# A change to a kernel

A Trainium2 kernel in raw Bass. Each change is traced through the code before it is run; then its result is given, and at the end why.

## The inputs

The reference program's inputs, by name, type and shape:

~~~text
x: float32 [32, 128, 128]
ctx_1024: float32 [32, 77, 128]
mask_SxS2_ik0: int32 [128, 77]
L0_xattn_Wq: float32 [128, 1024]
L0_xattn_bq: float32 [1024]
L0_xattn_Wk: float32 [128, 1024]
L0_xattn_bk: float32 [1024]
L0_xattn_Wv: float32 [128, 1024]
L0_xattn_bv: float32 [1024]
L0_xattn_Wo: float32 [1024, 128]
L0_xattn_bo: float32 [128]
L0_ffn_gate_w: float32 [8, 128]
L0_ffn_gate_up_w: float32 [8, 1024, 128]
L0_ffn_down_w: float32 [8, 128, 512]
L1_xattn_Wq: float32 [128, 128]
L1_xattn_bq: float32 [128]
L1_xattn_Wk: float32 [128, 128]
L1_xattn_bk: float32 [128]
L1_xattn_Wv: float32 [128, 128]
L1_xattn_bv: float32 [128]
L1_xattn_Wo: float32 [128, 128]
L1_xattn_bo: float32 [128]
L1_ffn_router_w: float32 [16, 128]
L1_ffn_gate_up_proj: float32 [16, 128, 256]
L1_ffn_down_proj: float32 [16, 128, 128]
L1_ffn_shared_gate_w: float32 [512, 128]
L1_ffn_shared_up_w: float32 [512, 128]
L1_ffn_shared_down_w: float32 [128, 512]
~~~

## The kernel

This version passes the check below. Parts that the changes do not touch are left out, as marked.

~~~python
from contextlib import ExitStack
import concourse.bass as bass
from concourse import mybir
F32 = mybir.dt.float32
I32 = mybir.dt.int32
ALU = mybir.AluOpType
ACT = mybir.ActivationFunctionType
AX_X = mybir.AxisListType.X
P = 128
NB = 32
SK = 77
D = 128
PAIRS = NB // 2
NH = 16
# ... lines 15 to 18 left out
NE1 = 16
SF = 512
# ... lines 21 to 28 stand in the diff
    stats, mv, v, h, y, t = scratch
    for k in range(n):
# ... lines 31 to 50 left out
    for wait in before_write:
        dve.wait_ge(*wait)
# ... lines 53 to 80 stand in the diff
        self.th_ready, self.th_done = sem("th_ready"), sem("th_done")
        self.y_ready, self.y_done = sem("y_ready"), sem("y_done")
def build(nc, a, out, stages="ABCD"):
    with ExitStack() as ctx:
        def sb(name, shape, dt=F32):
            return ctx.enter_context(nc.sbuf_tensor(name, shape, dt))
        def sem(name):
            return ctx.enter_context(nc.semaphore(name))
        ps = ctx.enter_context(nc.psum_tensor("ps", [P, 8, 512], F32))
        x_res = sb("x_res", [P, NB, D])
        ctxT = sb("ctxT", [P, NB * SK])
        ident = sb("ident", [P, P])
# ... lines 93 to 100 left out
        xh = sb("xh", [P, 2, D])
        xhT = sb("xhT", [P, 2 * P])
        qT = sb("qT", [P, C0, 2 * P])
        kbd = sb("kbd", [P, 2, C0, 2 * SK])
        vv = sb("vv", [SK, 2, C0 * P])
        sc = sb("sc", [P, 2, NH * SK])
# ... lines 107 to 111 left out
        xf = sb("xf", [P, 2, D])
        xfT = sb("xfT", [P, P])
# ... lines 114 to 132 stand in the diff
        ne_small = sb("ne_small", [P, 4, NH])
        w1 = sb("w1", [P, 4, D])
# ... lines 135 to 147 left out
        o1T = qT[:, 3, 0:P]
        xs = qT[:, 4, 0:2 * P].rearrange("p (s d) -> p s d", s=2)
# ... lines 150 to 170 stand in the diff
        kz = sem("kbd_zeroed")
        cp_ready = sem("cpair_ready")
# ... lines 173 to 181 left out
        xf_done, xf_stored = sem("xf_done"), [sem("xf_stored0"), sem("xf_stored1")]
        rt_ready, rt_done = sem("rt_ready"), sem("rt_done")
        rl_ready, rl_done = sem("rl_ready"), sem("rl_done")
        out_done = sem("out_done")
        ld_moe0 = sem("ld_moe0")
        ones_set = sem("ones_set")
        order_set = sem("order_set")
# ... lines 189 to 194 stand in the diff
            "xh", "xt", "xt_moved", "q", "q_moved", "k", "k_moved", "k_masked", "v", "v_moved", "v_spread", "s", "masked", "max", "sub",
            "exp", "sum", "rinv", "p", "t", "pt", "ot", "ot_moved", "wo", "wo_part", "x", "xf", "rt", "rt_moved", "rt_kept", "rl",
            "rl_moved", "top", "top_exp", "score", "xs")}
        xs_stored = [sem("xs_stored0"), sem("xs_stored1")]
        sh = {k: sem("sh_" + k) for k in ("gate", "up", "act", "h", "down", "added")}
        y1_loaded, final_done = [sem(f"y1_loaded{g}") for g in range(NB // GROUP)], sem("final_done")
        block = ctx.enter_context(nc.Block())
        @block.sync
        def _(sp):
# ... lines 204 to 223 left out
            sp.dma_start(bv1[:, :], a["bv1"].rearrange("(o n) -> o n", o=1).broadcast_to([SK, D])).then_inc(ld_small, 16)
            sp.dma_start(bo1[:, :], a["bo1"].rearrange("(o n) -> o n", o=1).broadcast_to([P, D])).then_inc(ld_small, 16)
# ... lines 226 to 274 stand in the diff
            def normalise(b, s):
                pool.wait_ge(rinv_done, b + 1)
                p = sc[:, s, :].rearrange("p (h k) -> p h k", h=NH)
                nc.gpsimd.tensor_tensor(p, p, rinv[:, s, :].unsqueeze(2).broadcast_to([P, NH, SK]), ALU.mult).then_inc(p_done, 1)
# ... lines 279 to 281 left out
            with pool.Fori(0, PAIRS - 1) as i:
                pool.wait_ge(v_ready, 4 * i + 4)
                copy_contexts(i + 1)
# ... lines 285 to 323 stand in the diff
                pool.wait_ge(c["k_moved"], i + 1)
                if not (isinstance(b, int) and b < 2):
# ... lines 326 to 337 left out
            def normalise1(b, s):
                pool.wait_ge(c["rinv"], b + 1)
                p = sc[:, s, :].rearrange("p (h k) -> p h k", h=NH)
                nc.gpsimd.tensor_tensor(p, p, rinv[:, s, :].unsqueeze(2).broadcast_to([P, NH, SK]), ALU.mult).then_inc(c["p"], 1)
# ... lines 342 to 347 stand in the diff
            pool.wait_ge(ld_small, 16 * SMALL_LOADS)
# ... lines 349 to 357 stand in the diff
                if not last:
# ... lines 359 to 364 stand in the diff
                keep_xT(b0)
                if not last:
                    mask_keys(b1 + 2, i + 1, 1)
                    normalise1(b0 + 2, 0)
                    spread_values(b1 + 2, 1)
# ... lines 370 to 381 stand in the diff
                act.wait_ge(xt_ready, i + 1)
                nc.scalar.copy(xhT[:, :], ps[:, 5, 0:2 * P]).then_inc(xt_done, 1)
# ... lines 384 to 404 left out
            def body(i, first=False, last=False):
# ... lines 406 to 438 left out
            body(0, first=True)
# ... lines 440 to 486 stand in the diff
                    nc.scalar.copy(dst, src).then_inc(done, 1)
# ... lines 488 to 519 left out
            def body1(i, first=False, last=False):
# ... lines 521 to 561 left out
            body1(0, first=True)
# ... lines 563 to 569 stand in the diff
                    act.wait_ge(sh["gate"], 4 * g + k + 1)
                    if not (isinstance(g, int) and g == 0 and k < 2):
# ... lines 572 to 578 stand in the diff
            def norm_inputs(i):
                free = () if isinstance(i, int) and i == 0 else ((xt_ready, i),)
                rows = [x_res[:, bass.ds(2 * i + s, 1), :].rearrange("p o d -> p (o d)") for s in range(2)]
                layernorm(dve, rows, [xh[:, s, :] for s in range(2)], ln_a, free).then_inc(xh_done, 1)
            def move_k(i):
                for n, (c0, c1, bank) in enumerate(((0, 3, 7), (3, 6, 5), (6, 8, 6))):
                    dve.wait_ge(k_ready, 3 * i + n + 1)
                    m = c1 - c0
                    for half in range(2):
                        lo = 64 * half
                        for s in range(2):
                            src = ps[lo:lo + 64, bank, 0:m * 2 * SK].rearrange("p (c s k) -> p c s k", c=m, s=2)[:, :, s, :]
                            last = nc.vector.tensor_tensor(kbd[lo:lo + 64, s, c0:c1, half * SK:(half + 1) * SK], src,
# ... lines 592 to 625 left out
            def residual_and_norm(i, s):
# ... lines 627 to 629 left out
                dve.wait_ge(wo_ready, b + 1)
# ... lines 631 to 637 stand in the diff
                subtract_max(b1, 1)
                if not last:
                    norm_inputs(i + 1)
                move_oT(b0, 0)
                sums(b1, 1)
                move_oT(b0, 1)
                residual_and_norm(i, 0)
                if not last:
                    move_k(i + 1)
                    move_v(b0 + 2, 0, (7, 5))
                    subtract_max(b0 + 2, 0)
                move_oT(b1, 0)
                if not last:
                    sums(b0 + 2, 0)
                move_oT(b1, 1)
                residual_and_norm(i, 1)
                if not last:
                    move_v(b1 + 2, 1, (5, 6))
# ... lines 656 to 670 left out
            def route(L, logits, first_expert):
                ne, nt, n = L.ne, L.tiles, NB * L.ne
                count = [0]
                def then(ins):
                    count[0] += 1
                    ins.then_inc(L.step, 1)
                    dve.wait_ge(L.step, count[0])
# ... lines 678 to 684 left out
                incl, pos = grid(L.slots + 2), grid(L.slots + 1)
# ... lines 686 to 703 left out
                if L.slots == 2:
# ... lines 705 to 711 left out
                    then(nc.vector.tensor_tensor(e2, z, p2, ALU.add))
                    then(nc.vector.reciprocal(e2, e2))
# ... lines 714 to 720 stand in the diff
                fill, begin, end = (ne_small[:, k, 0:ne] for k in range(3))
                then(nc.vector.tensor_tensor(pos, incl, totals, ALU.subtract))
                then(nc.vector.tensor_scalar(rt_int[:, 0:ne], incl[:, NB - 1, :], (P - 1) / 2, 1.0 / P, ALU.add, ALU.mult))
                then(nc.vector.tensor_copy(fill, rt_int[:, 0:ne]))
                then(nc.vector.tensor_tensor_scan(end, ones[:, 0:ne], fill, 0.0, ALU.mult, ALU.add))
# ... lines 726 to 797 stand in the diff
            nc.vector.tensor_scalar(ne_small[:, 3, :], iota[:, 0:NH], -1.0, float(NE0), ALU.mult, ALU.add).then_inc(order_set, 1)
# ... lines 799 to 805 stand in the diff
                row = x_res[:, bass.ds(b, 1), :].rearrange("p o d -> p (o d)")
                dve.wait_ge(yin_loaded[s], 32 * (i + 1))
                nc.vector.scalar_tensor_tensor(out=row, in0=yin[:, s, 0, :], scalar=topw[:, 0, bass.ds(b, 1)], in1=row,
                                               op0=ALU.mult, op1=ALU.add).then_inc(comb_part, 1)
# ... lines 810 to 814 left out
            def norm_inputs1(i):
# ... lines 816 to 818 left out
                free = () if isinstance(i, int) and i == 0 else ((c["xt"], i),)
                layernorm(dve, [row_of(2 * i + s) for s in range(2)], [xh[:, s, :] for s in range(2)], ln_a, free).then_inc(c["xh"], 1)
            def subtract_max1(b, s):
# ... lines 822 to 825 left out
                for k, n in enumerate((6, 6, 4)):
                    last = nc.vector.tensor_tensor(d[:, 6 * k:6 * k + n, :], ps[:, k, 0:n * SK].rearrange("p (h k) -> p h k", h=n),
# ... lines 828 to 838 left out
            def residual_and_norm1(i, s):
# ... lines 840 to 846 left out
                free = () if isinstance(i, int) and i == 0 else ((c["rt"], b - 1),)
# ... lines 848 to 860 left out
                nc.vector.tensor_scalar(xs[:, s, :], xf[:, s, :], score[:, 3:4], None, ALU.mult).then_inc(c["xs"], 1)
            def body1(i, first=False, last=False):
                b0, b1_ = 2 * i, 2 * i + 1
                subtract_max1(b1_, 1)
                if not last:
                    norm_inputs1(i + 1)
                sums1(b1_, 1)
                if not first:
                    top_logit(b0 - 1)
                    scale_rows(i - 1, 1)
                residual_and_norm1(i, 0)
                if not last:
                    subtract_max1(b0 + 2, 0)
                    sums1(b0 + 2, 0)
                top_logit(b0)
                scale_rows(i, 0)
                residual_and_norm1(i, 1)
                if last:
                    top_logit(b1_)
                    scale_rows(i, 1)
# ... lines 881 to 901 left out
            dve.wait_ge(c["t"], 4 * NB)
# ... lines 903 to 910 stand in the diff
                    dve.wait_ge(sh["act"], 4 * g + k + 1)
                    dve.wait_ge(sh["up"], 4 * g + k + 1)
                    if k == 0 and not (isinstance(g, int) and g == 0):
                        dve.wait_ge(sh["down"], g)
                    nc.vector.tensor_tensor(shared_h[:, k, :], ps[:, 2 * s + 1, :], shared_gate[:, s, :], ALU.mult).then_inc(sh["h"], 1)
# ... lines 916 to 929 stand in the diff
            def transpose_inputs(i):
# ... lines 931 to 1012 left out
            def body(i, first=False, last=False):
# ... lines 1014 to 1050 left out
            with pe.Fori(1, PAIRS - 1) as i:
                body(i)
            body(PAIRS - 1, last=True)
# ... lines 1054 to 1135 stand in the diff
                pe.wait_ge(c["xh"], i + 1)
# ... lines 1137 to 1196 left out
            def body1(i, first=False, last=False):
# ... lines 1198 to 1233 left out
            body1(0, first=True)
            with pe.Fori(1, PAIRS - 1) as i:
# ... lines 1236 to 1244 stand in the diff
                    s = k % 2
                    if not (isinstance(g, int) and g == 0 and k < 2):
                        pe.wait_ge(sh["h"], 4 * g + k - 1)
                    nc.tensor.matmul(ps[:, 2 * s, :], shg[:, k * P:(k + 1) * P], rows, start=True, stop=True).then_inc(sh["gate"], 1)
                    nc.tensor.matmul(ps[:, 2 * s + 1, :], shu[:, k * P:(k + 1) * P], rows, start=True, stop=True).then_inc(sh["up"], 1)
                pe.wait_ge(sh["h"], 4 * g + 4)
                if not (isinstance(g, int) and g == 0):
                    pe.wait_ge(sh["added"], g)
                for t in range(GROUP):
                    for k in range(4):
# ... lines 1255 to 1271 stand in the diff
    return {
        "x": d["x"], "ctxT": np.ascontiguousarray(d["ctx_1024"].reshape(-1, D).T), "ident": np.eye(P, dtype=np.float32),
# ... lines 1274 to 1298 left out
~~~

## The check

Each version is built for the chip and then run in the instruction-level simulator with its race detector on. The run must end, and the outputs must be finite and agree with the reference within bounds. A version can fail by a data race, a semaphore race, a deadlock, NaN or inf, wrong values, a read of memory that it has not written, or a refusal by the build. The simulator fills memory that was never written with NaN and refuses most reads of bytes that still belong to an earlier tile.

## Change 1, to the kernel above

~~~diff
--- before.py
+++ after.py
@@ -21,8 +21,10 @@
 GROUP = 4
 EPS = 1e-5
 SMALL_LOADS = 11
+TURN = 8
+HALF = TURN // 2
+EARLY = 5
 RSQRT_MAGIC = float(0x5F3759DF)
-BF16 = mybir.dt.bfloat16
 TB = 3
 def layernorm(dve, srcs, dsts, scratch, before_write=()):
     n = len(srcs)
@@ -53,28 +55,27 @@
     for k in range(n):
         last = dve.tensor_scalar(dsts[k], srcs[k], mv[:, k, 0:1], y[:, k:k + 1], ALU.subtract, ALU.mult)
     return last
+def past(j, n):
+    return not isinstance(j, int) or j >= n
 class Experts:
     def __init__(self, nc, ctx, name, ne, slots, width):
         self.ne, self.slots, self.width = ne, slots, width
         self.rows = slots * NB * P
         self.tiles = self.rows // P + ne
-        assert self.tiles % 2 == 0 and self.rows < 2 ** 24
+        assert self.tiles % TURN == 0 and self.tiles * P < 2 ** 24
         def sem(what):
             return ctx.enter_context(nc.semaphore(f"{name}_{what}"))
         def sb(what, shape, dt=F32):
             return ctx.enter_context(nc.sbuf_tensor(f"{name}_{what}", shape, dt))
         self.step = sem("route_step")
-        self.mask_ready, self.rank_ready, self.place_ready = sem("mask_ready"), sem("rank_ready"), sem("place_ready")
-        self.hot_ready, self.hot_used = sem("hot_ready"), sem("hot_used")
-        self.list_ready = sem("list_ready")
-        self.place_col = sb("place_col", [P, slots * NB])
-        self.place_tile = sb("place_tile", [P, slots * NB])
-        self.row_list = sb("row_list", [P, self.tiles], I32)
+        self.mask_ready, self.rank_ready = sem("mask_ready"), sem("rank_ready")
+        self.place_ready, self.tiles_ready = sem("place_ready"), sem("tiles_ready")
+        self.zero_filled, self.rows_placed = sem("zero_filled"), sem("rows_placed")
+        self.place = sb("place", [P, slots * NB], I32)
         self.up_at = sb("up_at", [P, self.tiles], I32)
         self.down_at = sb("down_at", [P, self.tiles], I32)
         self.rows_loaded = [sem(f"rows_loaded{s}") for s in range(2)]
         self.rows_stored = [sem(f"rows_stored{s}") for s in range(2)]
-        self.idx_in, self.idx_out = sem("idx_in"), sem("idx_out")
         self.tx_ready, self.tx_done = sem("tx_ready"), sem("tx_done")
         self.gate_ready, self.up_ready = sem("gate_ready"), sem("up_ready")
         self.act_done, self.h_done = sem("act_done"), sem("h_done")
@@ -114,19 +115,17 @@
         logits0 = sb("logits0", [P, NB, NE0])
         ln_a = (sb("lna_st", [P, 2, 6]), sb("lna_mv", [P, 2, 2]), *(sb(f"lna_{k}", [P, 2]) for k in "vhyt"))
         ln_f = (sb("lnf_st", [P, 1, 6]), sb("lnf_mv", [P, 1, 2]), *(sb(f"lnf_{k}", [P, 1]) for k in "vhyt"))
-        xrows = nc.dram_tensor("xrows", (2 * NB * P, D), F32, kind="Internal").ap()
-        yrows = nc.dram_tensor("yrows", (2 * NB * P, D), F32, kind="Internal").ap()
         L0 = Experts(nc, ctx, "l0", NE0, 2, 512)
+        rows_all = sb("rows_all", [P, NB, D])
+        zeros = sb("zeros", [P, D])
+        xrows = nc.dram_tensor("xrows", (L0.tiles * P, D), F32, kind="Internal").ap()
+        yrows = nc.dram_tensor("yrows", (L0.tiles * P, D), F32, kind="Internal").ap()
         gu0 = sb("gu0", [P, NE0 * 1024])
         dn0 = sb("dn0", [P, NE0 * 512])
-        consts = sb("consts", [P, 2 * P + 2 * 2 * NB])
+        consts = sb("consts", [P, 2 * P])
         iota, tri = consts[:, 0:P], consts[:, P:2 * P]
-        row_parts = consts[:, 2 * P:]
         ones = sb("ones", [P, P])
-        hot_col = sb("hot_col", [P, 2, P], BF16)
-        hot_tile = sb("hot_tile", [P, 2, 2, L0.tiles], BF16)
-        idx_in = sb("idx_in_slot", [P, 2], I32)
-        idx_out = sb("idx_out_slot", [P, 2], I32)
+        pair_place = sb("pair_place", [P, 2, 2], I32)
         topw = sb("topw", [P, 2, NB])
         rt_small = sb("rt_small", [P, 6, 2 * NB])
         rt_int = sb("rt_int", [P, 2 * NB], I32)
@@ -150,21 +149,22 @@
         score = sb("score", [P, 4])
         logits1 = sb("logits1", [P, NB, NE1])
         xT_all = w0[:, :, :].rearrange("p a n -> p (a n)")
-        gu1 = gu0[:, 4096:4096 + NE1 * 2 * D]
+        y1 = gu0[:, 0:NB * D].rearrange("p (b d) -> p b d", d=D)
+        gu1 = gu0[:, NB * D:NB * D + NE1 * 2 * D]
         dn1 = dn0[:, 0:NE1 * D]
         shg, shu, shd = (dn0[:, 2048 + k * SF:2048 + (k + 1) * SF] for k in range(3))
         shared_gate = sb("shared_gate", [P, 2, 512])
         shared_h = qT[:, :, :].rearrange("p c q -> p (c q)").rearrange("p (c n) -> p c n", c=4)
-        xrows1 = nc.dram_tensor("xrows1", (NB * P, D), F32, kind="Internal").ap()
-        yrows1 = nc.dram_tensor("yrows1", (NB * P, D), F32, kind="Internal").ap()
         L1 = Experts(nc, ctx, "l1", NE1, 1, D)
-        xg = xh
+        xrows1 = nc.dram_tensor("xrows1", (L1.tiles * P, D), F32, kind="Internal").ap()
+        yrows1 = nc.dram_tensor("yrows1", (L1.tiles * P, D), F32, kind="Internal").ap()
+        r_scratch = sc[:, :, :].rearrange("p s n -> p (s n)")
+        xg = r_scratch[:, 0:TURN * D].rearrange("p (t d) -> p t d", d=D)
+        ysb = r_scratch[:, TURN * D:2 * TURN * D].rearrange("p (t d) -> p t d", d=D)
         xgT = qT[:, 0:1, :].rearrange("p a (s q) -> p (a s) q", s=2)
         gact = qT[:, 2:6, :].rearrange("p (s a) n -> p s (a n)", s=2)
         hmul = kbd[:, 0, :, :].rearrange("p c n -> p (c n)")[:, 0:1024].rearrange("p (s n) -> p s n", s=2)
         hT = kbd[:, 1, :, :].rearrange("p c n -> p (c n)")[:, 0:1024].rearrange("p (s n) -> p s n", s=2)
-        ysb = xf
-        r_scratch = sc[:, :, :].rearrange("p s n -> p (s n)")
         hold_mask = sb("hold_mask", [P, NB * NH])
         yin = oT[:, 0:4, :].rearrange("p (s k) d -> p s k d", s=2)
         ld = {k: sem("ld_" + k) for k in ("x", "ctx", "id", "wq", "wk", "wv", "wo", "gw")}
@@ -189,6 +189,7 @@
         w_sub, w_exp = sem("w_sub"), sem("w_exp")
         yin_loaded = [sem(f"yin_loaded{s}") for s in range(2)]
         comb_part, comb_done = sem("comb_part"), sem("comb_done")
+        zeros_set, pair_place_ready = sem("zeros_set"), sem("pair_place_ready")
         ld_small, ld_moe1 = sem("ld_small"), sem("ld_moe1")
         mask_step, v1z = sem("mask_step"), sem("v1m_zeroed")
         c = {k: sem("c_" + k) for k in (
@@ -226,49 +227,55 @@
             sp.dma_start(gw1[:, :], a["gw1"]).then_inc(ld_small, 16)
             sp.dma_start(head_rows[:, :], a["head_rows"]).then_inc(ld_small, 16)
             sp.dma_start(mask_in[:, :], a["mask"]).then_inc(ld_small, 16)
+            sp.wait_ge(zeros_set, 1)
+            for L, rows in ((L0, xrows), (L1, xrows1)):
+                sp.dma_start(rows.rearrange("(t p) d -> p t d", p=P),
+                             zeros[:, :].unsqueeze(1).broadcast_to([P, L.tiles, D])).then_inc(L.zero_filled, 16)
             with sp.Fori(0, PAIRS) as i:
                 for s in range(2):
                     sp.wait_ge(xf_done, 2 * i + s + 1)
-                    for slot in range(2):
-                        sp.dma_start(xrows[bass.ds((2 * i + s) * P + slot * NB * P, P), :], xf[:, s, :]).then_inc(xf_stored[s], 16)
-            for s in range(2):
-                sp.wait_ge(L0.rows_stored[s], 16 * L0.tiles // 2)
-            def load_expert_rows(i, s):
-                for k in range(2):
-                    sp.dma_start(yin[:, s, k, :], yrows[bass.ds((2 * i + s) * P + k * NB * P, P), :]).then_inc(yin_loaded[s], 16)
-            def store_scaled_rows(i, s):
-                sp.wait_ge(c["xs"], 2 * i + s + 1)
-                sp.dma_start(xrows1[bass.ds((2 * i + s) * P, P), :], xs[:, s, :]).then_inc(xs_stored[s], 16)
-            for s in range(2):
-                load_expert_rows(0, s)
+                    sp.dma_start(rows_all[:, bass.ds(2 * i + s, 1), :], xf[:, s:s + 1, :]).then_inc(xf_stored[s], 16)
+            def move_tiles(L, xrows, yrows):
+                def tiles_of(rows, g):
+                    return rows[bass.ds(g * HALF * P, HALF * P), :].rearrange("(t p) d -> p t d", p=P)
+                def load(g, h):
+                    sp.dma_start(xg[:, h * HALF:(h + 1) * HALF, :], tiles_of(xrows, g)).then_inc(L.rows_loaded[h], 16)
+                def body(i, last=False):
+                    for h in range(2):
+                        g = 2 * i + h
+                        if not last:
+                            sp.wait_ge(L.tx_ready, HALF * (g + 1))
+                            load(g + 2, h)
+                        sp.wait_ge(L.y_done, HALF * (g + 1))
+                        sp.dma_start(tiles_of(yrows, g), ysb[:, h * HALF:(h + 1) * HALF, :]).then_inc(L.rows_stored[h], 16)
+                sp.wait_ge(L.tiles_ready, 1)
+                sp.wait_ge(L.rows_placed, 16 * L.slots * NB)
+                load(0, 0)
+                load(1, 1)
+                with sp.Fori(0, L.tiles // TURN - 1) as i:
+                    body(i)
+                body(L.tiles // TURN - 1, last=True)
+                for h in range(2):
+                    sp.wait_ge(L.rows_stored[h], 16 * L.tiles // TURN)
+            move_tiles(L0, xrows, yrows)
             sp.dma_start(gu1, a["gu1"]).then_inc(ld_moe1, 16)
             sp.dma_start(dn1, a["dn1"]).then_inc(ld_moe1, 16)
             for weights, name in ((shg, "shg"), (shu, "shu"), (shd, "shd")):
                 sp.dma_start(weights, a[name]).then_inc(ld_moe1, 16)
-            for s in range(2):
-                sp.wait_ge(comb_done, s + 1)
-                load_expert_rows(1, s)
-            with sp.Fori(2, PAIRS) as i:
+            with sp.Fori(0, PAIRS) as i:
                 for s in range(2):
-                    sp.wait_ge(comb_done, 2 * i + s - 1)
-                    load_expert_rows(i, s)
-                for s in range(2):
-                    store_scaled_rows(i - 2, s)
-            for i in (PAIRS - 2, PAIRS - 1):
-                for s in range(2):
-                    store_scaled_rows(i, s)
-            for s in range(2):
-                sp.wait_ge(L1.rows_stored[s], 16 * L1.tiles // 2)
-            y1 = yrows1.rearrange("(b p) d -> p b d", p=P)
+                    sp.wait_ge(c["xs"], 2 * i + s + 1)
+                    sp.dma_start(rows_all[:, bass.ds(2 * i + s, 1), :], xs[:, s:s + 1, :]).then_inc(xs_stored[s], 16)
+            move_tiles(L1, xrows1, yrows1)
             for g in range(NB // GROUP):
-                sp.dma_start(gu0[:, g * GROUP * D:(g + 1) * GROUP * D].rearrange("p (b d) -> p b d", d=D),
-                             y1[:, g * GROUP:(g + 1) * GROUP, :]).then_inc(y1_loaded[g], 16)
-            sp.wait_ge(final_done, NB // GROUP)
-            sp.dma_start(out.rearrange("b s d -> s b d"), x_res[:, :, :]).then_inc(out_done, 16)
-            sp.wait_ge(out_done, 16)
+                sp.wait_ge(final_done, g + 1)
+                sp.dma_start(out[g * GROUP:(g + 1) * GROUP].rearrange("b s d -> s b d"),
+                             x_res[:, g * GROUP:(g + 1) * GROUP, :]).then_inc(out_done, 16)
+            sp.wait_ge(out_done, 16 * NB // GROUP)
         @block.gpsimd
         def _(pool):
             nc.gpsimd.memset(kbd[:, :, :, :], 0.0).then_inc(kz, 1)
+            nc.gpsimd.memset(zeros[:, :], 0.0).then_inc(zeros_set, 1)
             nc.gpsimd.memset(ones[:, :], 1.0).then_inc(ones_set, 1)
             def copy_contexts(i):
                 nc.gpsimd.tensor_copy(cpair[:, :], ctxT[:, bass.ds(i * 2 * SK, 2 * SK)]).then_inc(cp_ready, 1)
@@ -285,39 +292,15 @@
                 normalise(2 * i + 1, 1)
                 normalise(2 * i + 2, 0)
             normalise(NB - 1, 1)
-            def move_rows(L, xrows, yrows):
-                def fetch(i, s):
-                    j = 2 * i + s
-                    nc.gpsimd.tensor_copy(idx_in[:, s:s + 1], L.row_list[:, bass.ds(j, 1)]).then_inc(L.idx_in, 1)
-                    pool.wait_ge(L.idx_in, j + 1)
-                    nc.gpsimd.indirect_dma_start(xg[:, s, :], None, xrows[0:L.rows, :], bass.IndirectOffsetOnAxis(idx_in[:, s:s + 1], 0),
-                                                 bounds_check=bound, oob_is_err=False).then_inc(L.rows_loaded[s], 16)
-                def store(i, s):
-                    j = 2 * i + s
-                    nc.gpsimd.tensor_copy(idx_out[:, s:s + 1], L.row_list[:, bass.ds(j, 1)]).then_inc(L.idx_out, 1)
-                    pool.wait_ge(L.idx_out, j + 1)
-                    pool.wait_ge(L.y_done, j + 1)
-                    nc.gpsimd.indirect_dma_start(yrows[0:L.rows, :], bass.IndirectOffsetOnAxis(idx_out[:, s:s + 1], 0), ysb[:, s, :], None,
-                                                 bounds_check=bound, oob_is_err=False).then_inc(L.rows_stored[s], 16)
-                def body(i, first=False, last=False):
-                    for s in range(2):
-                        if not last:
-                            pool.wait_ge(L.tx_ready, 2 * i + s + 1)
-                            fetch(i + 1, s)
-                        if not first:
-                            pool.wait_ge(L.rows_stored[s], 16 * i)
-                        store(i, s)
-                pool.wait_ge(L.list_ready, 1)
-                bound = pool.to_reg(L.rows - 1)
-                fetch(0, 0)
-                fetch(0, 1)
-                body(0, first=True)
-                with pool.Fori(1, L.tiles // 2 - 1) as i:
-                    body(i)
-                body(L.tiles // 2 - 1, last=True)
-            for s in range(2):
-                pool.wait_ge(xf_stored[s], 32 * PAIRS)
-            move_rows(L0, xrows, yrows)
+            def place_rows(L, stored, xrows):
+                for s in range(2):
+                    pool.wait_ge(stored[s], 16 * PAIRS)
+                pool.wait_ge(L.zero_filled, 16)
+                pool.wait_ge(L.place_ready, 1)
+                for n in range(L.slots * NB):
+                    nc.gpsimd.indirect_dma_start(xrows, bass.IndirectOffsetOnAxis(L.place[:, n:n + 1], 0), rows_all[:, n % NB, :],
+                                                 None).then_inc(L.rows_placed, 16)
+            place_rows(L0, xf_stored, xrows)
             def copy_contexts1(i):
                 nc.gpsimd.tensor_copy(cpair[:, :], ctxT[:, bass.ds(i * 2 * SK, 2 * SK)]).then_inc(cp_ready, 1)
             def mask_keys(b, i, s):
@@ -342,6 +325,22 @@
             def keep_xT(b):
                 pool.wait_ge(c["rt_moved"], b + 1)
                 nc.gpsimd.tensor_copy(xT_all[:, bass.ds(b * P, P)], xfT[:, :]).then_inc(c["rt_kept"], 1)
+            def fetch_results(i, s):
+                if not (isinstance(i, int) and i == 0):
+                    pool.wait_ge(comb_done, 2 * i + s - 1)
+                copied = 2 * i + s + 1 if isinstance(i, int) else pool.to_reg(2 * i + s + 1)
+                nc.gpsimd.tensor_copy(pair_place[:, s, :].unsqueeze(1),
+                                      L0.place[:, :].rearrange("p (k b) -> p b k", k=2)[:, bass.ds(2 * i + s, 1), :]
+                                      ).then_inc(pair_place_ready, 1)
+                pool.wait_ge(L0.rows_stored[0], 16 * L0.tiles // TURN)
+                pool.wait_ge(pair_place_ready, copied)
+                for k in range(2):
+                    nc.gpsimd.indirect_dma_start(yin[:, s, k, :], None, yrows,
+                                                 bass.IndirectOffsetOnAxis(pair_place[:, s, k:k + 1], 0)).then_inc(yin_loaded[s], 16)
+            for h in range(2):
+                pool.wait_ge(L0.rows_stored[h], 16 * L0.tiles // TURN)
+            fetch_results(0, 0)
+            fetch_results(0, 1)
             nc.gpsimd.memset(v1m[:, :, :, :], 0.0).then_inc(v1z, 1)
             pool.wait_ge(v1z, 1)
             copy_contexts1(0)
@@ -349,9 +348,11 @@
             mask_keys(0, 0, 0)
             spread_values(0, 0)
             mask_keys(1, 0, 1)
+            fetch_results(1, 0)
+            fetch_results(1, 1)
             normalise1(0, 0)
             spread_values(1, 1)
-            def body1(i, first=False, last=False):
+            def body1(i, first=False, last=False, fetch=True):
                 b0, b1 = 2 * i, 2 * i + 1
                 if not first:
                     keep_xT(b0 - 1)
@@ -359,6 +360,9 @@
                     pool.wait_ge(c["v"], 2 * i + 2)
                     copy_contexts1(i + 1)
                 normalise1(b1, 1)
+                if fetch:
+                    fetch_results(i + 2, 0)
+                    fetch_results(i + 2, 1)
                 if not last:
                     mask_keys(b0 + 2, i + 1, 0)
                     spread_values(b0 + 2, 0)
@@ -370,12 +374,16 @@
                 else:
                     keep_xT(b1)
             body1(0, first=True)
-            with pool.Fori(1, PAIRS - 1) as i:
+            with pool.Fori(1, PAIRS - 2) as i:
                 body1(i)
-            body1(PAIRS - 1, last=True)
-            for s in range(2):
-                pool.wait_ge(xs_stored[s], 16 * PAIRS)
-            move_rows(L1, xrows1, yrows1)
+            body1(PAIRS - 2, fetch=False)
+            body1(PAIRS - 1, last=True, fetch=False)
+            place_rows(L1, xs_stored, xrows1)
+            for h in range(2):
+                pool.wait_ge(L1.rows_stored[h], 16 * L1.tiles // TURN)
+            for b in range(NB):
+                nc.gpsimd.indirect_dma_start(y1[:, b, :], None, yrows1, bass.IndirectOffsetOnAxis(L1.place[:, b:b + 1], 0)
+                                             ).then_inc(y1_loaded[b // GROUP], 16)
         @block.scalar
         def _(act):
             def move_xT(i):
@@ -440,47 +448,42 @@
             with act.Fori(1, PAIRS - 1) as i:
                 body(i)
             body(PAIRS - 1, last=True)
-            def experts(L, func, up_bank):
+            def experts(L, func):
                 def move_xT(j, s):
                     act.wait_ge(L.tx_ready, j + 1)
+                    if past(j, 2):
+                        act.wait_ge(L.up_ready, j - 1)
                     nc.scalar.copy(xgT[:, s, :], ps[:, 4, 0:P]).then_inc(L.tx_done, 1)
                 def gate(j, s):
                     act.wait_ge(L.gate_ready, j + 1)
+                    if past(j, 2):
+                        act.wait_ge(L.h_done, j - 1)
                     nc.scalar.activation(gact[:, s, 0:L.width], ps[:, 2 * s, 0:L.width], func).then_inc(L.act_done, 1)
-                def move_y(i, s, first=False):
-                    j = 2 * i + s
+                def move_y(j, t, i):
                     act.wait_ge(L.y_ready, j + 1)
-                    if not first:
-                        act.wait_ge(L.rows_stored[s], 16 * i)
-                    nc.scalar.copy(ysb[:, s, :], ps[:, 7, 0:D]).then_inc(L.y_done, 1)
-                def body(i, first=False, second=False, last=False):
-                    j = 2 * i
-                    if not first:
-                        act.wait_ge(L.up_ready, j)
-                    move_xT(j + 1, 1)
-                    if not first:
-                        act.wait_ge(L.h_done, j - 1)
-                    gate(j, 0)
-                    if not first:
-                        move_y(i - 1, 1, first=second)
-                    if not last:
-                        act.wait_ge(L.up_ready, j + 1)
-                        move_xT(j + 2, 0)
-                    if not first:
-                        act.wait_ge(L.h_done, j)
-                    gate(j + 1, 1)
-                    move_y(i, 0, first=first)
+                    if t % HALF == 0 and past(j, TURN):
+                        act.wait_ge(L.rows_stored[t // HALF], 16 * i)
+                    nc.scalar.copy(ysb[:, t, :], ps[:, 7, 0:D]).then_inc(L.y_done, 1)
+                def body(i, first=False, last=False):
+                    for t in range(TURN):
+                        j = TURN * i + t
+                        if not (last and t == TURN - 1):
+                            move_xT(j + 1, (t + 1) % 2)
+                        gate(j, t % 2)
+                        if t:
+                            move_y(j - 1, t - 1, i)
+                        elif not first:
+                            move_y(j - 1, TURN - 1, i - 1)
                 move_xT(0, 0)
                 body(0, first=True)
-                body(1, second=True)
-                with act.Fori(2, L.tiles // 2 - 1) as i:
+                with act.Fori(1, L.tiles // TURN - 1) as i:
                     body(i)
-                body(L.tiles // 2 - 1, last=True)
-                move_y(L.tiles // 2 - 1, 1)
+                body(L.tiles // TURN - 1, last=True)
+                move_y(L.tiles - 1, TURN - 1, L.tiles // TURN - 1)
             act.wait_ge(w_sub, 1)
             nc.scalar.activation(rt_small[:, 3, 0:NB], rt_small[:, 3, 0:NB], ACT.Exp)
             nc.scalar.activation(r_scratch[:, 512:512 + NB * NE0], r_scratch[:, 512:512 + NB * NE0], ACT.Exp).then_inc(w_exp, 1)
-            experts(L0, ACT.Gelu, None)
+            experts(L0, ACT.Gelu)
             def move1(ready, count, dst, src, done, bias=None):
                 act.wait_ge(ready, count)
                 if bias is None:
@@ -563,7 +566,6 @@
             with act.Fori(1, PAIRS - 1) as i:
                 body1(i)
             body1(PAIRS - 1, last=True)
-            experts(L1, ACT.Silu, None)
             def shared(g):
                 for k in range(4):
                     s = k % 2
@@ -572,7 +574,11 @@
                         act.wait_ge(sh["h"], 4 * g + k - 1)
                     nc.scalar.activation(shared_gate[:, s, :], ps[:, 2 * s, :], ACT.Silu).then_inc(sh["act"], 1)
             shared(0)
-            with act.Fori(1, NB // GROUP) as g:
+            with act.Fori(1, EARLY) as g:
+                shared(g)
+            act.wait_ge(sh["down"], EARLY)
+            experts(L1, ACT.Silu)
+            with act.Fori(EARLY, NB // GROUP) as g:
                 shared(g)
         @block.vector
         def _(dve):
@@ -631,7 +637,7 @@
                 dve.wait_ge(wo_part, b + 1)
                 nc.vector.tensor_tensor(row, ps[:, 7, 0:D], row, ALU.add).then_inc(wo_done, 1)
                 dve.drain()
-                free = () if isinstance(i, int) and i == 0 else ((xf_stored[s], 32 * i), (rt_ready, b - 1))
+                free = () if isinstance(i, int) and i == 0 else ((xf_stored[s], 16 * i), (rt_ready, b - 1))
                 layernorm(dve, [row], [xf[:, s, :]], ln_f, free).then_inc(xf_done, 1)
             def body(i, last=False):
                 b0, b1 = 2 * i, 2 * i + 1
@@ -714,7 +720,7 @@
                     then(nc.vector.tensor_tensor(topw[:, 0, :], z, e2, ALU.mult))
                     then(nc.vector.tensor_tensor(topw[:, 1, :], p2, e2, ALU.mult))
                 dve.wait_ge(L.rank_ready, 2)
-                totals = ps[:, 1, 0:n].rearrange("p (b e) -> p b e", e=ne)
+                totals = ps[:, 7, 0:n].rearrange("p (b e) -> p b e", e=ne)
                 for e in range(ne):
                     last = nc.vector.tensor_tensor_scan(incl[:, :, e], ones[:, 0:NB], totals[:, :, e], 0.0, ALU.mult, ALU.add)
                 then(last)
@@ -726,72 +732,43 @@
                 then(nc.vector.tensor_tensor(begin, end, fill, ALU.subtract))
                 then(nc.vector.tensor_scalar(begin, begin, float(P), None, ALU.mult))
                 then(nc.vector.tensor_tensor(pos, pos, over_b(begin), ALU.add))
-                then(nc.vector.tensor_tensor(pos, pos, ps[:, 0, 0:n].rearrange("p (b e) -> p b e", e=ne), ALU.add))
+                then(nc.vector.tensor_tensor(pos, pos, ps[:, 6, 0:n].rearrange("p (b e) -> p b e", e=ne), ALU.add))
                 m = L.slots * NB
                 at = rt_small[:, 4, 0:m]
                 for k in range(L.slots):
                     then(nc.vector.tensor_tensor(eq, masks[k], pos, ALU.mult))
                     then(nc.vector.tensor_reduce(at[:, k * NB:(k + 1) * NB], eq, AX_X, ALU.add))
-                then(nc.vector.tensor_scalar(rt_int[:, 0:m], at, -(P - 1) / 2, 1.0 / P, ALU.add, ALU.mult))
-                then(nc.vector.tensor_copy(L.place_tile[:, 0:m], rt_int[:, 0:m]))
-                then(nc.vector.scalar_tensor_tensor(out=L.place_col[:, 0:m], in0=L.place_tile[:, 0:m], scalar=-float(P), in1=at,
-                                                    op0=ALU.mult, op1=ALU.add))
+                then(nc.vector.tensor_copy(L.place[:, 0:m], at))
+                nc.vector.tensor_copy(ne_small[:, 0, 0:1], at[:, 0:1]).then_inc(L.place_ready, 1)
                 past = r_scratch[:, 0:nt * ne].rearrange("p (j e) -> p j e", e=ne)
                 then(nc.vector.tensor_tensor(past, iota[:, 0:nt].unsqueeze(2).broadcast_to([P, nt, ne]),
                                              end.unsqueeze(1).broadcast_to([P, nt, ne]), ALU.is_ge))
                 expert = r_scratch[:, 1024:1024 + nt]
                 then(nc.vector.tensor_reduce(expert, past, AX_X, ALU.add))
                 then(nc.vector.tensor_scalar(L.up_at[:, :], expert, float(ne - 1), float(2 * L.width), ALU.min, ALU.mult))
-                nc.vector.tensor_scalar(L.down_at[:, :], expert, float(ne - 1), float(L.width), ALU.min, ALU.mult).then_inc(L.place_ready, 1)
-            def one_hot(L):
-                dve.wait_ge(L.place_ready, 1)
-                def hot(i, s):
-                    n = 2 * i + s
-                    nc.vector.tensor_scalar(hot_col[:, s, :], iota, L.place_col[:, bass.ds(n, 1)], None, ALU.is_equal)
-                    nc.vector.scalar_tensor_tensor(out=hot_tile[:, s, :, 0:L.tiles],
-                                                   in0=iota[:, 0:L.tiles].unsqueeze(1).broadcast_to([P, 2, L.tiles]),
-                                                   scalar=L.place_tile[:, bass.ds(n, 1)],
-                                                   in1=row_parts[:, bass.ds(2 * n, 2)].unsqueeze(2).broadcast_to([P, 2, L.tiles]),
-                                                   op0=ALU.is_equal, op1=ALU.mult).then_inc(L.hot_ready, 1)
-                hot(0, 0)
-                hot(0, 1)
-                with dve.Fori(1, L.slots * NB // 2) as i:
-                    for s in range(2):
-                        dve.wait_ge(L.hot_used, 2 * i + s - 1)
-                        hot(i, s)
-                dve.wait_ge(L.hot_used, L.slots * NB)
-                t = r_scratch[:, 0:L.tiles]
-                nc.vector.tensor_scalar(t, ps[:, 2, 0:L.tiles], 64.0, -1.0, ALU.mult, ALU.add).then_inc(L.place_ready, 1)
-                dve.wait_ge(L.place_ready, 2)
-                nc.vector.tensor_tensor(L.row_list[:, :], t, ps[:, 2, L.tiles:2 * L.tiles], ALU.add).then_inc(L.list_ready, 1)
+                nc.vector.tensor_scalar(L.down_at[:, :], expert, float(ne - 1), float(L.width), ALU.min, ALU.mult).then_inc(L.tiles_ready, 1)
             def experts(L):
                 def multiply(j, s):
                     dve.wait_ge(L.act_done, j + 1)
                     dve.wait_ge(L.up_ready, j + 1)
+                    if past(j, 2):
+                        dve.wait_ge(L.th_ready, j - 1)
                     nc.vector.tensor_tensor(hmul[:, s, 0:L.width], ps[:, 2 * s + 1, 0:L.width], gact[:, s, 0:L.width], ALU.mult).then_inc(L.h_done, 1)
                 def move_hT(j, s):
                     dve.wait_ge(L.th_ready, j + 1)
+                    if past(j, 2):
+                        dve.wait_ge(L.y_ready, j - 1)
                     nc.vector.tensor_copy(hT[:, s, 0:L.width], ps[:, 5 + s, 0:L.width]).then_inc(L.th_done, 1)
-                def body(i, first=False, second=False):
-                    j = 2 * i
-                    if not first:
-                        if not second:
-                            dve.wait_ge(L.y_ready, j - 2)
-                        move_hT(j - 1, 1)
-                        dve.wait_ge(L.th_ready, j - 1)
-                    multiply(j, 0)
-                    if not first:
-                        dve.wait_ge(L.y_ready, j - 1)
-                    move_hT(j, 0)
-                    if not first:
-                        dve.wait_ge(L.th_ready, j)
-                    multiply(j + 1, 1)
+                def body(i, first=False):
+                    for t in range(TURN):
+                        j = TURN * i + t
+                        if not (first and t == 0):
+                            move_hT(j - 1, (t - 1) % 2)
+                        multiply(j, t % 2)
                 body(0, first=True)
-                body(1, second=True)
-                with dve.Fori(2, L.tiles // 2) as i:
+                with dve.Fori(1, L.tiles // TURN) as i:
                     body(i)
-                dve.wait_ge(L.y_ready, L.tiles - 2)
-                move_hT(L.tiles - 1, 1)
+                move_hT(L.tiles - 1, (L.tiles - 1) % 2)
             dve.wait_ge(rl_done, NB)
             dve.wait_ge(ld_small, 16 * SMALL_LOADS)
             dve.wait_ge(ones_set, 1)
@@ -799,7 +776,6 @@
             dve.wait_ge(order_set, 1)
             dve.wait_ge(t_ready, 4 * NB)
             route(L0, logits0[:, :, :], ne_small[:, 3, 0:NE0])
-            one_hot(L0)
             experts(L0)
             def combine(i, s):
                 b = 2 * i + s
@@ -903,8 +879,6 @@
             nc.vector.tensor_scalar(ne_small[:, 3, :], iota[:, 0:NH], -1.0, float(NE1), ALU.mult, ALU.add).then_inc(order_set, 1)
             dve.wait_ge(order_set, 2)
             route(L1, logits1[:, :, :], ne_small[:, 3, 0:NE1])
-            one_hot(L1)
-            experts(L1)
             def shared(g):
                 for k in range(4):
                     s = k % 2
@@ -916,14 +890,19 @@
                 dve.wait_ge(sh["down"], g + 1)
                 rows = x_res[:, bass.ds(GROUP * g, GROUP), :]
                 nc.vector.tensor_tensor(rows, ps[:, 4, :].rearrange("p (b d) -> p b d", d=D), rows, ALU.add).then_inc(sh["added"], 1)
+            for s in range(2):
+                dve.wait_ge(xs_stored[s], 16 * PAIRS)
             shared(0)
-            with dve.Fori(1, NB // GROUP) as g:
+            with dve.Fori(1, EARLY) as g:
+                shared(g)
+            experts(L1)
+            with dve.Fori(EARLY, NB // GROUP) as g:
                 shared(g)
             for g in range(NB // GROUP):
-                dve.wait_ge(y1_loaded[g], 16)
+                dve.wait_ge(y1_loaded[g], 16 * GROUP)
                 dve.wait_ge(sh["added"], g + 1)
                 rows = x_res[:, g * GROUP:(g + 1) * GROUP, :]
-                nc.vector.tensor_tensor(rows, rows, gu0[:, g * GROUP * D:(g + 1) * GROUP * D].rearrange("p (b d) -> p b d", d=D),
+                nc.vector.tensor_tensor(rows, rows, y1[:, g * GROUP:(g + 1) * GROUP, :],
                                         ALU.add).then_inc(final_done, 1)
         @block.tensor
         def _(pe):
@@ -1054,82 +1033,62 @@
             def ranks(L):
                 pe.wait_ge(L.mask_ready, 1)
                 n = NB * L.ne
-                nc.tensor.matmul(ps[:, 0, 0:n], tri, hold_mask[:, 0:n], start=True, stop=True).then_inc(L.rank_ready, 1)
-                nc.tensor.matmul(ps[:, 1, 0:n], ones[:, :], hold_mask[:, 0:n], start=True, stop=True).then_inc(L.rank_ready, 1)
-            def row_numbers(L):
-                last_n = L.slots * NB - 1
-                def add(i, s):
-                    n = 2 * i + s
-                    pe.wait_ge(L.hot_ready, n + 1)
-                    const = isinstance(n, int)
-                    nc.tensor.matmul(ps[:, 2, 0:2 * L.tiles], hot_col[:, s, :],
-                                     hot_tile[:, s, :, :].rearrange("p a j -> p (a j)")[:, 0:2 * L.tiles] if L.tiles == hot_tile.shape[3]
-                                     else hot_tile[:, s, :, 0:L.tiles],
-                                     start=const and n == 0, stop=const and n == last_n).then_inc(L.hot_used, 1)
-                add(0, 0)
-                add(0, 1)
-                with pe.Fori(1, L.slots * NB // 2 - 1) as i:
-                    add(i, 0)
-                    add(i, 1)
-                add(L.slots * NB // 2 - 1, 0)
-                add(L.slots * NB // 2 - 1, 1)
+                nc.tensor.matmul(ps[:, 6, 0:n], tri, hold_mask[:, 0:n], start=True, stop=True).then_inc(L.rank_ready, 1)
+                nc.tensor.matmul(ps[:, 7, 0:n], ones[:, :], hold_mask[:, 0:n], start=True, stop=True).then_inc(L.rank_ready, 1)
             def experts(L, up_w, down_w):
                 w, chunks = L.width, L.width // P
-                def turn_rows(i, s):
-                    pe.wait_ge(L.rows_loaded[s], 16 * (i + 1))
-                    nc.tensor.transpose(ps[:, 4, 0:P], xg[:, s, :], ident[:, :]).then_inc(L.tx_ready, 1)
-                def gate_or_up(j, s, half, ready):
-                    at = pe.value_load(L.up_at[0:1, bass.ds(j, 1)], min_val=0, max_val=(L.ne - 1) * 2 * w)
-                    nc.tensor.matmul(ps[:, 2 * s + half, 0:w], xgT[:, s, :], up_w[:, bass.ds(at + half * w, w)],
-                                     start=True, stop=True).then_inc(ready, 1)
+                def turn_rows(j, t, i):
+                    if past(j, 1):
+                        pe.wait_ge(L.tx_done, j)
+                    if t % HALF == 0:
+                        pe.wait_ge(L.rows_loaded[t // HALF], 16 * (i + 1))
+                    nc.tensor.transpose(ps[:, 4, 0:P], xg[:, t, :], ident[:, :]).then_inc(L.tx_ready, 1)
                 def turn_hidden(j, s):
                     pe.wait_ge(L.h_done, j + 1)
+                    if past(j, 2):
+                        pe.wait_ge(L.th_done, j - 1)
                     for c in range(chunks):
                         mm = nc.tensor.transpose(ps[:, 5 + s, c * P:(c + 1) * P], hmul[:, s, c * P:(c + 1) * P], ident[:, :])
                     mm.then_inc(L.th_ready, 1)
                 def down(j, s):
                     at = pe.value_load(L.down_at[0:1, bass.ds(j, 1)], min_val=0, max_val=(L.ne - 1) * w)
                     pe.wait_ge(L.th_done, j + 1)
+                    if past(j, 1):
+                        pe.wait_ge(L.y_done, j)
                     for c in range(chunks):
                         mm = nc.tensor.matmul(ps[:, 7, 0:D], hT[:, s, c * P:(c + 1) * P], down_w[:, bass.ds(at + c * D, D)],
                                               start=c == 0, stop=c == chunks - 1)
                     mm.then_inc(L.y_ready, 1)
-                def tile(i, s, first=False, second=False, last=False):
-                    j = 2 * i + s
-                    if not last:
+                def body(i, first=False, last=False):
+                    for t in range(TURN):
+                        j, s = TURN * i + t, t % 2
+                        if t < TURN - 1:
+                            turn_rows(j + 1, t + 1, i)
+                        elif not last:
+                            turn_rows(j + 1, 0, i + 1)
+                        at = pe.value_load(L.up_at[0:1, bass.ds(j, 1)], min_val=0, max_val=(L.ne - 1) * 2 * w)
                         pe.wait_ge(L.tx_done, j + 1)
-                        turn_rows(i + s, 1 - s)
-                    else:
-                        pe.wait_ge(L.tx_done, j + 1)
-                    if not (first or second):
-                        pe.wait_ge(L.h_done, j - 1)
-                    gate_or_up(j, s, 0, L.gate_ready)
-                    if not first:
-                        if not (second or isinstance(j, int) and j < 4):
-                            pe.wait_ge(L.th_done, j - 2)
-                        turn_hidden(j - 1, 1 - s)
-                    gate_or_up(j, s, 1, L.up_ready)
-                    if not first:
-                        if not second:
-                            pe.wait_ge(L.y_done, j - 1)
-                        down(j - 1, 1 - s)
-                turn_rows(0, 0)
-                tile(0, 0, first=True)
-                tile(0, 1, second=True)
-                tile(1, 0)
-                tile(1, 1)
-                with pe.Fori(2, L.tiles // 2 - 1) as i:
-                    tile(i, 0)
-                    tile(i, 1)
-                tile(L.tiles // 2 - 1, 0)
-                tile(L.tiles // 2 - 1, 1, last=True)
+                        if past(j, 2):
+                            pe.wait_ge(L.h_done, j - 1)
+                        nc.tensor.matmul(ps[:, 2 * s, 0:w], xgT[:, s, :], up_w[:, bass.ds(at, w)],
+                                         start=True, stop=True).then_inc(L.gate_ready, 1)
+                        if not (first and t == 0):
+                            turn_hidden(j - 1, 1 - s)
+                        nc.tensor.matmul(ps[:, 2 * s + 1, 0:w], xgT[:, s, :], up_w[:, bass.ds(at + w, w)],
+                                         start=True, stop=True).then_inc(L.up_ready, 1)
+                        if not (first and t == 0):
+                            down(j - 1, 1 - s)
+                pe.wait_ge(L.tiles_ready, 1)
+                turn_rows(0, 0, 0)
+                body(0, first=True)
+                with pe.Fori(1, L.tiles // TURN - 1) as i:
+                    body(i)
+                body(L.tiles // TURN - 1, last=True)
                 turn_hidden(L.tiles - 1, 1)
-                pe.wait_ge(L.y_done, L.tiles - 1)
                 down(L.tiles - 1, 1)
             pe.wait_ge(ld_small, 16 * SMALL_LOADS)
             pe.wait_ge(ones_set, 1)
             ranks(L0)
-            row_numbers(L0)
             pe.wait_ge(ld_moe0, 32)
             experts(L0, gu0, dn0)
             def transpose_inputs1(i):
@@ -1236,9 +1195,7 @@
                 body1(i)
             body1(PAIRS - 1, last=True)
             ranks(L1)
-            row_numbers(L1)
             pe.wait_ge(ld_moe1, 16 * 5)
-            experts(L1, gu1, dn1)
             def shared(g):
                 rows = xT_all[:, bass.ds(g * GROUP * P, GROUP * P)]
                 for k in range(4):
@@ -1255,17 +1212,21 @@
                         mm = nc.tensor.matmul(ps[:, 4, t * D:(t + 1) * D], shared_h[:, k, t * P:(t + 1) * P], shd[:, k * D:(k + 1) * D],
                                               start=k == 0, stop=k == 3)
                 mm.then_inc(sh["down"], 1)
-            pe.wait_ge(L1.h_done, L1.tiles)
             pe.wait_ge(c["rt_kept"], NB)
             shared(0)
-            with pe.Fori(1, NB // GROUP) as g:
+            with pe.Fori(1, EARLY) as g:
+                shared(g)
+            pe.wait_ge(sh["added"], EARLY)
+            experts(L1, gu1, dn1)
+            pe.wait_ge(L1.tx_done, L1.tiles)
+            pe.wait_ge(L1.h_done, L1.tiles)
+            with pe.Fori(EARLY, NB // GROUP) as g:
                 shared(g)
 def lay_out(inputs):
     import numpy as np
     d = {k: np.asarray(v) for k, v in inputs.items()}
     iota = np.broadcast_to(np.arange(P, dtype=np.float32), (P, P))
-    number = 1 + np.arange(P)[:, None] + P * np.arange(2 * NB)[None, :]
-    consts = np.concatenate([iota, np.triu(np.ones((P, P), np.float32), 1), np.stack([number // 64, number % 64], 2).reshape(P, -1)], 1).astype(np.float32)
+    consts = np.concatenate([iota, np.triu(np.ones((P, P), np.float32), 1)], 1)
     turned = lambda w: np.ascontiguousarray(np.asarray(w).T)
     up = np.asarray(d["L0_ffn_gate_up_w"])
     down = np.asarray(d["L0_ffn_down_w"])
~~~

### Trace

1. Hunks in order.
- Constants TURN=8, HALF=4, EARLY=5; BF16 goes; `past(j, n)` is added.
- `Experts` loses the row-list and index semaphores and gains `tiles_ready`, `zero_filled`, `rows_placed` and an I32 `place`.
- Buffers: `rows_all`, `zeros` and `pair_place` are added; `xrows`/`yrows` grow to tiles*P rows; `y1` takes gu0[0:4096]; `xg`/`ysb` move from xh/xf into `sc`.
- Sync: zero fill, SBUF-to-SBUF row keeping, `move_tiles`, grouped output stores.
- Pool: `place_rows` scatter, `fetch_results` gather, y1 gather.
- Act, DVE, PE: the experts loop becomes turns of 8; ranks move to banks 6 and 7; `one_hot`/`row_numbers` go; shared groups 0 to 4 run before the L1 experts.
- `lay_out`: consts loses its row parts.

2. Sizes. `gu1` ends at 4096+16*256 = 8192 columns, and the old slice ended there too, so it fits a `gu0` of NE0*1024 with NE0=8. NE0's own line is left out; with 8, L0 has 64+8 = 72 tiles and L1 has 32+16 = 48, both multiples of 8. `sc` has 2*16*77 = 2464 columns; `xg` is 0..1023 and `ysb` 1024..2047, inside. SBUF grows by about 15 KiB per partition; the total cannot be formed because allocations are left out.

3. Is `place` right? `pos` is exclusive prefix plus `begin` plus the strict-triangle rank, so zero-based in expert-padded order. `then(nc.vector.tensor_copy(L.place[:, 0:m], at))` waits, and the next copy raises `place_ready`. That copy overwrites `fill` column 0 after `begin` has used it. Values stay below 9216, exact in fp32 and I32. Column n is slot n//32, block n%32, which matches `rows_all[:, n % NB, :]`. Places are distinct, so no scatter repeats an index, which the Trainium skill's DMA engine page requires within one DMA. The local `past` in `route` hides the function only there.

4. Are padding rows ever unwritten? The zero fill covers all tiles after `zeros_set`; `place_rows` waits `zero_filled` 16 before scattering. `yrows` is stored for every tile. No NaN arises from padding.

5. Row keeping. xf is rewritten for pair i after `xf_stored[s]` reaches 16*i: i=1 waits 16, one store per slot and pair. Pool waits 16*16 before the scatter. For L1, sync overwrites `rows_all` only after `move_tiles(L0)`, which waited `rows_placed` 16*64. Many scatters share one semaphore, but only the total is waited for.

6. `move_tiles`, L0. load(0,0) and load(1,1); i=0,h=0 waits tx_ready 4 and loads g=2; h=1 waits 8 and loads 3. The Fori runs i=0..7, the last load is g=17 of 0..17. PE at tile 7 calls `turn_rows(8, 0, 1)` and waits `rows_loaded[0]` 32, the second load. Only one load per half is in flight, because the next needs tx_ready past that half. Stores: act at tile 8 waits `rows_stored[0]` 16*1, at tile 12 `rows_stored[1]` 16; correct. The end totals 16*72//8 = 144 per half, nine stores each. L1: six turns, 96.

7. The experts pipeline at tile j, first trips and middle.
- PE `turn_rows(j+1)` waits tx_done j+1, so bank 4 has been read.
- Gate and up banks 2s, 2s+1 wait h_done j-1, meaning tile j-2 was multiplied, after its act_done.
- Act rewrites xgT[s] for j+1 after up_ready j, tile j-1's; gact[s] after h_done j-1.
- `turn_hidden(j-1)` waits th_done j-2 (user j-3 moved); `move_hT(j-1)` waits y_ready j-2; `multiply(j)` waits th_ready j-1; `down(j-1)` waits y_done j-1.
For ints at j=0,1 the conditions skip; in the Fori `past` is true. The last tile 71 is s=1 and is finished after the loop on all three engines.

8. Can it lock? At PE iteration j, tx_done j+1 needs act's `move_xT(j)`, in act iteration j-1, which needs up_ready j-1, already issued. h_done j for `turn_hidden(j-1)` needs `multiply(j-1)` in DVE iteration j-1, and up(j-1) was issued in PE iteration j-1. Act's `move_y(j-1)` needs down(j-1), issued after up(j), neither of which needs a later act step. Sync's store wait on y_done 4(g+1) delays only load g+3. No cycle.

9. Reuse of `sc` as `xg`/`ysb`. Route reads `r_scratch` until `expert`, whose last reader raises `tiles_ready`; sync and PE wait for it. In layer 1, DVE overwrites `sc` in `subtract_max1`: are the ysb stores finished? Pool waits both L0.rows_stored halves at 144 before `fetch_results(0, 0)`, and DVE's `combine` waits `yin_loaded`. The caller of `combine` inside the layer-1 prologue is left out, but `norm_inputs1` cannot yield rows without it.

10. `fetch_results`. pair_place_ready counts 1,2,3.. equal 2i+s+1. Pair i waits comb_done 2i+s-1: pair 1 waits 1 and 2; pair 15 waits 29 and 30. Combine(i-1,s) followed both gathers, so yin and pair_place are free. Trips: prologue 0 and 1; body1(0) fetches 2; the Fori 1..13 fetches 3..15. The inner wait names only half 0; half 1 was awaited once already. Pool's body1(i) fetch needs DVE `norm_inputs1(i+1)`, which comes before `sums1(b1_, 1)`, which `normalise1(b1, 1)` already awaited; its yin came a body earlier. No lock.

11. Banks 6 and 7 for ranks. L0: mask_ready follows rl_done, so attention has left the banks; the experts reach 6 and 7 only after h_done, which follows route on DVE. L1: shared groups use banks 0 to 4, so route's reads do not collide.

12. Shared groups around experts(L1). shared_h covers all of qT, xs included: DVE waits xs_stored 256 first. Act then waits sh["down"] 5 before writing xgT/gact there; PE waits sh["added"] 5 before bank 4. Afterwards PE waits tx_done 48 and h_done 48, releasing banks 0 to 4; DVE's shared_h writes wait sh["up"], raised after PE's last xgT read. Pool's scatter does not depend on shared work. No cycle.

13. gu0[0:4096] was read by the L0 experts and, as `v1m`, by layer 1's attention, both before L1's rows_stored. Four gathers per group make 64, which DVE awaits. Output: eight stores, 128 = 16*32//4.

14. New operands. The gathers and scatters use [P,1] I32 offsets on the Pool queue; the SBUF copy on sync neither casts nor transposes. PE now has many more `value_load`s per unrolled turn; register allocation is not printed and the Trainium skill does not say.

15. Weighing. No printed line leaves an access unordered or a count off. The riskiest new access is `ysb` in `sc` against layer 1's score writes, closed by Pool's `pool.wait_ge(L0.rows_stored[h], 16 * L0.tiles // TURN)` ahead of the first fetch. Residual doubt rests on unseen space and register limits. The forecast is a pass.

Verdict before the run: it passes the check (chance of passing: 77 in 100).

### Result

The version passed the check.

## Why change 1 passed

A near version failed with a data race:

~~~text
RaceCondition: Single-core race (core 0)
WRITE(qT) without proper synchronization with prior op READ(qT) that updates xs_stored0 to 256, but this WRITE only waited on xs_stored0 >= 240. The prior op is SDMA packets on HWDGE queue of SP (qSPDynamicHW) engines 0,1,2,3,4,5,6,7,8,9,10,11,12,13,14,15 (#130 on engine 0).
Prior Instruction I-196 :  SP DMACopy out=[dt.float32@rows_all_set:R[SP_tmp_194][[4096, 128], [1, 128]]] in=[dt.float32@qT_set+1024:[[2048, 128], [1, 128]]] queue=qSPDynamicHW mode=Copy oob_is_err=True cce_op=AluOpType.bypass single_packet=False ant_dge_precooked=False  update:S[xs_stored0]+=16
[cut]
~~~

From that version to this one:

~~~diff
--- before.py
+++ after.py
@@ -891,4 +891,6 @@
                 rows = x_res[:, bass.ds(GROUP * g, GROUP), :]
                 nc.vector.tensor_tensor(rows, ps[:, 4, :].rearrange("p (b d) -> p b d", d=D), rows, ALU.add).then_inc(sh["added"], 1)
+            for s in range(2):
+                dve.wait_ge(xs_stored[s], 16 * PAIRS)
             shared(0)
             with dve.Fori(1, EARLY) as g:
~~~

`xs` and `shared_h` are both views of `qT`. `xs` is `qT[:, 4, 0:2 * P]`, so slot 0 starts at element 1024 of the 2048-element row. `shared_h` cuts the same row into four 512-element pieces, and piece k = 2 covers 1024 to 1535, hence both `xs` slots.

The last `xs` store on each semaphore must therefore have read `qT` before DVE writes `sh["h"]` data there. `dve.wait_ge(xs_stored[s], 16 * PAIRS)` before `shared(0)` ensures it: 16 * 16 = 256 on each.

The near version lacks just those two lines. Its message names I-196, the SP copy reading `qT_set+1024`, which raises `xs_stored0` to 256, while the write had waited only for 240, the count of 15 stores. The message does not print the writing instruction; `shared_h[:, k, :]` at k = 2 is the likely one.

Pool's own wait for 256 in `place_rows` orders Pool, not DVE, and `shared(0)` now runs ahead of `experts(L1)`, so no expert result stands between the stores and the overwrite. The deciding rule comes from the code's aliases and the message: a DMA's read of its source is finished when its semaphore reaches the full count, and the Trainium skill's DMA page says that only the full count means that all the data has landed.

The trace in hindsight. The forecast was right. Step 12 decided it: it saw that `shared_h` covers `xs` and quoted the 256 count. Step 15 ranks `ysb` in `sc` as riskiest; the near run shows the `xs` overlap as a proven risk.

Two slips. Step 7, "For ints at j=0,1 the conditions skip": the `past(j, 1)` waits already hold at j = 1. Step 2, "about 15 KiB": the printed allocations net 16912 - 2480 = 14432 bytes with 72 and 48 tiles, about 14.1 KiB.

Step 2's NE0 = 8, step 9's `combine` caller and step 11's attention banks rest on left-out lines. The pass settles space and register limits for the build, and the locks in simulation; it settles nothing about the chip.

To carry over. When a stage is moved earlier and writes a buffer that aliases a DMA's source, check that the writing engine itself waits for the last store's full count, or for something issued after another engine's wait for it, as DVE does with `yin_loaded` in step 9; a wait on another engine's queue alone orders only that engine.
